# A change to a kernel

A Trainium2 kernel in raw Bass. Each change is traced through the code before it is run; then its result is given, and at the end why.

## The inputs

From the reference program:

~~~python
kernel_name = 'mk_decoder_preln_d1_seqx_r4_f1fa40'
~~~

The reference program's inputs, by name, type and shape:

~~~text
x: float32 [8, 256, 512]
ctx_2048: float32 [8, 256, 512]
mask_Bx1x2048_fk1: float32 [8, 1, 512]
L0_attn_W_qkv: float32 [8192, 512]
L0_attn_W_z: float32 [4096, 512]
L0_attn_W_b: float32 [32, 512]
L0_attn_W_a: float32 [32, 512]
L0_attn_conv_w: float32 [8192, 1, 4]
L0_attn_dt_bias: float32 [32]
L0_attn_A_log: float32 [32]
L0_attn_norm_w: float32 [128]
L0_attn_W_out: float32 [512, 4096]
L0_xattn_Wq: float32 [256, 256]
L0_xattn_bq: float32 [256]
L0_xattn_Wk: float32 [256, 256]
L0_xattn_bk: float32 [256]
L0_xattn_Wv: float32 [256, 256]
L0_xattn_bv: float32 [256]
L0_ffn_W1: float32 [2048, 512]
L0_ffn_W2: float32 [512, 2048]
L0_ffn_W3: float32 [2048, 512]
~~~

## The kernel

This version passes the check below. Parts that the changes do not touch are left out, as marked.

~~~python
from contextlib import ExitStack
import numpy as np
import concourse.bass as bass
from concourse import mybir
F32 = mybir.dt.float32
F32R = mybir.dt.float32r
F16 = mybir.dt.float16
ALU = mybir.AluOpType
ACT = mybir.ActivationFunctionType
AX_X = mybir.AxisListType.X
P = 128
BATCH, SEQ, HID = 8, 256, 512
TILES = BATCH * SEQ // P
TOK = BATCH * SEQ
KT = HID // P
HK, PV, TAPS = 16, 2, 4
NV = HK * PV
CHUNKS = 2 + 2 * PV
WIN = 512
NSEC = TOK // WIN
PIECES = CHUNKS + PV
RING = 4
LEVELS = 7
TRI = SEQ + P
LOG_EXP = "natural_log_exp_and_others"
# ... lines 26 to 28 left out
FH = 2048
FC = FH // P
HC = HID // (2 * BATCH)
class Section:
    def __init__(self, head, k):
        self.head, self.k = head, k
    def __add__(self, d):
        return Section(self.head, self.k + d)
    def is_first(self):
        return isinstance(self.head, int) and self.head * NSEC + self.k == 0
class Event:
    def __init__(self, sem, per_round):
        self.sem, self.n = sem, per_round
    def wait(self, eng, rnd, idx):
        if isinstance(rnd, Section):
            eng.wait_ge(self.sem, rnd.head * (NSEC * self.n) + (rnd.k * self.n + idx + 1))
        else:
            eng.wait_ge(self.sem, rnd * self.n + (idx + 1))
    def wait_before(self, eng, rnd):
        if isinstance(rnd, Section):
            if not rnd.is_first():
                self.wait(eng, rnd + -1, self.n - 1)
        elif not isinstance(rnd, int) or rnd > 0:
            eng.wait_ge(self.sem, rnd * self.n)
class Memory:
    def __init__(self, nc, ctx):
        self.nc, self.ctx = nc, ctx
    def sb(self, name, shape, dt=F32):
        return self.ctx.enter_context(self.nc.sbuf_tensor(name, shape, dt))
    def ps(self, name, shape=(P, 512), dt=F32):
        return self.ctx.enter_context(self.nc.psum_tensor(name, list(shape), dt))
    def sem(self, name):
# ... lines 61 to 68 stand in the diff
        lmask32 = m.sb("lmask32", [P, LEVELS, P])
        stats = m.sb("ln1_stats", [P, TILES, 6])
        mv = m.sb("ln1_mv", [P, TILES, 2])
        rstd = m.sb("ln1_rstd", [P, TILES])
        lnv = m.sb("ln1_lnv", [P, TILES])
        xn = [m.sb(f"ln1_xn{i}", [P, HID]) for i in range(QT)]
# ... lines 75 to 79 left out
        v = m.sb("gate_v", [P, TILES, NV])
        eb = m.sb("gate_eb", [P, TILES, NV])
        sp_ = m.sb("gate_sp", [P, TILES, NV])
# ... lines 83 to 91 stand in the diff
            "stats_done", "mv_done", "lnv_done", "rstd_done", "normed", "turned", "hi_done", "lo_done"))
        split, product, taken, gturned, copied, step, astep = (m.sem("gate_" + n) for n in (
            "wab_split", "product", "taken", "turned", "copied", "dve_step", "act_step"))
        rows_turned, rows_done, rows_out = (m.sem("gate_" + n) for n in ("rows_turned", "rows_done", "rows_out"))
        block = ctx.enter_context(nc.Block())
        @block.sync
        def _(sp):
            xv = a["x"].rearrange("b (c p) d -> p (b c) d", p=P)
            def load_x(r):
                sp.dma_start(x_all[:, QT * r:QT * (r + 1), :], xv[:, QT * r:QT * (r + 1), :]).then_inc(x_in[r], 16)
# ... lines 102 to 105 left out
            sp.dma_start(gate_const[:, :, :], a["gate_const"]).then_inc(loaded, 16)
            sp.dma_start(small[:, 4:5], a["norm_w"]).then_inc(loaded, 16)
            load_x(2)
            load_x(3)
            sp.dma_start(lmask32[:, :, :], a["lmask"]).then_inc(loaded, 16)
            sp.dma_start(conv_w[:, :], a["conv_w"]).then_inc(loaded, 16)
            sp.wait_ge(rows_done, NSEC)
# ... lines 113 to 115 left out
            sp.wait_ge(loaded, 64)
        @block.tensor
        def _(pe):
            def turn_tokens(r):
                for i in range(QT):
                    pe.wait_ge(normed, QT * r + i + 1)
                    if r:
                        pe.wait_ge(lo_done, QT * (r - 1) + i + 1)
# ... lines 124 to 126 left out
            def gate_products(r):
                pe.wait_ge(lo_done, QT * (r + 1))
# ... lines 129 to 225 left out
        def _(act):
            def deviations(r):
                o = slice(QT * r, QT * (r + 1))
                act.wait_ge(mv_done, QT * (r + 1))
                act.activation(lnv[:, o], mv[:, o, 1], ACT.Ln, bias=cols["ln_eps"]).then_inc(lnv_done, 1)
# ... lines 231 to 238 left out
            def take(r):
                act.wait_ge(product, r + 1)
                act.activation(gt[:, r * WIN:(r + 1) * WIN], wide[r % 2][0:2 * NV, :], ACT.Copy).then_inc(taken, 1)
# ... lines 242 to 255 left out
            for j in range(2):
                act.wait_ge(gturned, 8 * (j + 1))
                act.activation(g[:, j * 8:(j + 1) * 8, :], bank[j][:, :].rearrange("p (i h) -> p i h", i=8),
# ... lines 259 to 261 left out
            act.wait_ge(loaded, 64)
# ... lines 263 to 265 left out
            act.wait_ge(astep, 3)
            act.activation(sp_[:, :, :], sp_[:, :, :], ACT.Ln, bias=cols["one"]).then_inc(astep, 1)
# ... lines 268 to 274 stand in the diff
        WIDE = 5
        WC = KT * P
        KEY, QUERY, VALUE, GATE = 0, 1, 2, 2 + PV
# ... lines 278 to 292 stand in the diff
        beta_diag = m.sb("beta_diag", [P, NM, TRI + 2])
        dec = m.sb("decays", [P, NM, TRI + 2])
        a_t = m.sb("a_t", [P, NM, TRI])
        b_t = m.sb("b_t", [P, NM, TRI])
        a_n = m.sb("i_minus_a", [P, 2, NM * P], F16)
        ez16 = [e[:, :].bitcast(F16) for e in ez]
        W = NM * P
        H = W // 2
# ... lines 301 to 319 stand in the diff
        for name, n in dict(
                pj=4, cin=4, c3=4, cv=12, pz=2, ez=2, zc=2, e1=2, lz=2, rz=2, sz=2,
                beta_s=1, bd=8, conv_t=1,
                ksq=1, kssp=1, kss=1, kln=1, krn=1, kn=1, kq=4, dec=4,
                vt=2, vc=2, vr=1, at=4, bt=4, an=2, u0=2, t0=2,
                xp=2 * LEVELS - 2, xm=2 * (WIDE - 1), xa=6, tu=2 * LEVELS - 2, tc=2 * LEVELS - 2, uc=2,
                d0p=2, d0=2, rd0=2, rp=2, res=2, dp2=2, delta=2, cp=1, rhs1=1, rhs1r=1,
                op=2, osq=2, oss=2, oln=2, ors=2, g1=2, g2=2, ghi=2, glo=2, y=4, yadd=4).items():
# ... lines 328 to 349 left out
        def pe_project(pe, t, bp, j, hk_w, s, lo, hi):
            if lo == 0:
# ... lines 352 to 360 left out
                elif not s.is_first():
                    E["yadd"].wait(pe, s + -1, j - 2)
# ... lines 363 to 368 left out
                mm.then_inc(E["pj" if j < GATE else "pz"].sem, 1)
# ... lines 370 to 373 left out
        def pe_kq(pe, t, i):
# ... lines 375 to 380 left out
            bank, right, o = kq_bank[i], (kn, cv[QUERY])[i // 2], (i % 2) * SEQ
# ... lines 382 to 393 left out
        def pe_out_norms(pe, s, p, more):
            E["osq"].wait(pe, s, p)
            if more:
                E["at"].wait(pe, s + 1, 3)
            pe.matmul(sum_bank[p][:, :], ones, osq[p][:, :], start=True, stop=True).then_inc(E["oss"].sem, 1)
        def pe_y(pe, s, hk, i, bank_read, lo=0, hi=3 * PV):
            if i == 0 and lo == 0:
                E["ghi"].wait(pe, s, 1)
                E["glo"].wait(pe, s, 1)
                w_split.wait(pe, hk, PIECES - 1)
            if lo == 0:
                if i < 2:
                    E[bank_read[0]].wait(pe, bank_read[1], bank_read[2] + i)
                else:
                    E["yadd"].wait(pe, s, i - 2)
            for n in range(lo, hi):
                p = n // 3
                a, b = ((g_hi, wo_hi), (g_hi, wo_lo), (g_lo, wo_hi))[n % 3]
                mm = pe.matmul(pj[i % 2][:, :], a[p][:, i * P:(i + 1) * P], b[:, p, :], start=(n == 0),
                               stop=(n == 3 * PV - 1))
            if hi == 3 * PV:
                mm.then_inc(E["y"].sem, 1)
# ... lines 416 to 430 left out
            mm.then_inc(E["xp"].sem, 1)
# ... lines 432 to 454 left out
        def pe_section(pe, s, bp, hk, prev, nxt, first, more):
# ... lines 456 to 502 left out
            E["d0"].wait(pe, s, 0)
            pe_group(pe, xp[1], lambda q: a_t[:, q, 0:P], d0[:, :].bitcast(F32), "rp")
            proj(GATE, lo=4, hi=8)
            E["res"].wait(pe, s, 0)
# ... lines 507 to 517 left out
            E["d0"].wait(pe, s, 1)
            pe_group(pe, xp[1], lambda q: a_t[:, q, SEQ:TRI], d0[:, :].bitcast(F32), "rp")
            proj(GATE + 1, 1)
            E["res"].wait(pe, s, 1)
# ... lines 522 to 527 left out
            for p in range(PV):
                for bl in range(2):
# ... lines 530 to 533 left out
                    mm = pe.matmul(xp[p][:, o + P:o + SEQ], delta[1][:, mat(q)],
                                   b_t[:, q, SEQ:TRI], start=False, stop=True, skip_group_check=True)
                mm.then_inc(E["op"].sem, 1)
        def pe_prologue(pe):
            first = Section(0, 0)
            for j in range(GATE):
                if j == VALUE + 1:
                    pe_norms(pe, first)
                pe_project(pe, first, 0, j, 0, None, 0, 3 * KT)
# ... lines 543 to 553 stand in the diff
                E["cv"].wait_before(act, t)
            else:
                E["cv"].wait(act, t, (j - 2) * 3 + 2)
            (E["kq"], E["kq"], E["vt"], E["vt"])[j].wait_before(act, t)
            E["conv_t"].wait(act, t, 0)
            act.activation(cin[j % 2][:, :, TAPS - 1:],
                           pj[j % 2][:, :].rearrange("p (b t) -> p b t", b=2), ACT.Copy)\
               .then_inc(E["cin"].sem, 1)
            act.activation(cv[j][:, :], pj[j % 2][:, :], ACT.Copy,
                           scale=conv_t[:, j * TAPS + TAPS - 1:(j + 1) * TAPS])\
               .then_inc(E["c3"].sem, 1)
        def act_gate(act, s, p):
            E["pz"].wait(act, s, p)
            E["sz"].wait_before(act, s)
            act.activation(ez[p][:, :], pj[p][:, :], ACT.Exp, scale=-1.0).then_inc(E["ez"].sem, 1)
            E["g2"].wait_before(act, s)
            act.activation(sz[p][:, :], pj[p][:, :], ACT.Copy).then_inc(E["zc"].sem, 1)
        def act_sigmoid(act, s, p):
            E["e1"].wait(act, s, p)
            act.activation(ez[p][:, :], ez[p][:, :], ACT.Ln).then_inc(E["lz"].sem, 1)
            E["lz"].wait(act, s, p)
            act.activation(ez[p][:, :], ez[p][:, :], ACT.Exp, scale=-1.0).then_inc(E["rz"].sem, 1)
        def act_square(act, t, s):
# ... lines 577 to 579 left out
            act.activation(ksq[:, :], cv[KEY][:, :], ACT.Square).then_inc(E["ksq"].sem, 1)
        def act_norm_guard(act, t):
            E["kssp"].wait(act, t, 0)
            E["kn"].wait_before(act, t)
            act.activation(krn[:, :], ms[0][:, :], ACT.Relu, bias=cols["minus_floor"]).then_inc(E["kss"].sem, 1)
        def act_norms(act, t):
            E["kss"].wait(act, t, 0)
            act.activation(krn[:, :], krn[:, :], ACT.Ln, scale=SS_SCALE, bias=cols["ss_floor"]).then_inc(E["kln"].sem, 1)
            E["kln"].wait(act, t, 0)
            act.activation(krn[:, :], krn[:, :], ACT.Exp, scale=-0.5, bias=cols["half_ln_scale"])\
               .then_inc(E["krn"].sem, 1)
        def act_out_norms(act, s, p):
            E["oss"].wait(act, s, p)
            act.activation(gat[p][:, :], sum_bank[p][:, :], ACT.Ln, scale=1.0 / P, bias=cols["rms_eps"])\
               .then_inc(E["oln"].sem, 1)
            E["oln"].wait(act, s, p)
            act.activation(gat[p][:, :], gat[p][:, :], ACT.Exp, scale=-0.5).then_inc(E["ors"].sem, 1)
        def act_out_squares(act, s):
            for p in range(PV):
                E["op"].wait(act, s, p)
                act.activation(osq[p][:, :], xp[p][:, :], ACT.Square).then_inc(E["osq"].sem, 1)
        def act_round_gated(act, s, p):
            E["g2"].wait(act, s, p)
            act.activation(g_hi[p][:, :], gat[p][:, :], ACT.Copy).then_inc(E["ghi"].sem, 1)
        def act_section(act, s, bp, hk, prev, nxt, first, more):
# ... lines 605 to 660 left out
            act.activation(d0[:, :], xp[0][:, :], ACT.Copy).then_inc(E["d0"].sem, 1)
# ... lines 662 to 669 left out
            act.activation(d0[:, :], xp[0][:, :], ACT.Copy).then_inc(E["d0"].sem, 1)
# ... lines 671 to 684 left out
        def act_x(act, s, lv, c):
            E["xp"].wait(act, s, 2 * (lv - 1) + c)
# ... lines 687 to 700 left out
        def act_prologue(act):
# ... lines 702 to 705 left out
            for q in range(NM):
# ... lines 707 to 710 left out
            act_conv(act, first, VALUE)
            act_norm_guard(act, first)
            act_norms(act, first)
# ... lines 714 to 725 stand in the diff
               .then_inc(E["beta_s"].sem, 1)
        def dve_conv_weights(dve, t, hk):
            E["cv"].wait_before(dve, t)
            E["c3"].wait_before(dve, t)
            dve.tensor_scalar(conv_t[:, :], conv_w[:, bass.ds(hk * (GATE * TAPS), GATE * TAPS)], 1.0, None, ALU.mult)\
               .then_inc(E["conv_t"].sem, 1)
        def dve_conv(dve, t, j, between=()):
            for tap in (2, 1, 0):
# ... lines 734 to 740 left out
                dve.scalar_tensor_tensor(out=out, in0=cin[j % 2][:, :, tap:tap + SEQ],
                                         scalar=conv_t[:, j * TAPS + tap:j * TAPS + tap + 1], in1=out,
                                         op0=ALU.mult, op1=ALU.add).then_inc(E["cv"].sem, 1)
                if between and tap:
                    between[2 - tap]()
        def dve_gate(dve, s, p):
            E["ez"].wait(dve, s, p)
            dve.tensor_scalar(ez[p][:, :], ez[p][:, :], 2.0 ** 63, 1.0, ALU.min, ALU.add).then_inc(E["e1"].sem, 1)
        def dve_normed(dve, t):
            E["krn"].wait(dve, t, 0)
            dve.tensor_tensor(kn[:, :], cv[KEY][:, :], krn[:, :], ALU.mult).then_inc(E["kn"].sem, 1)
        def dve_decays(dve, t, q):
# ... lines 753 to 756 left out
            dve.tensor_tensor_scan(dec[:, i, :], dec[:, i, :], beta_diag[:, i, :], 0.0, ALU.mult, ALU.add).then_inc(E["dec"].sem, 1)
# ... lines 758 to 773 left out
        def dve_gated_rest(dve, s, p):
            E["ghi"].wait(dve, s, p)
            dve.tensor_tensor(g_lo[p][:, :], gat[p][:, :], g_hi[p][:, :].bitcast(F32), ALU.subtract)\
                .then_inc(E["glo"].sem, 1)
# ... lines 778 to 790 left out
        def dve_gated(dve, s):
            for p in range(PV):
                E["ors"].wait(dve, s, p)
                dve.scalar_tensor_tensor(out=gat[p][:, :], in0=xp[p][:, :], scalar=cols["norm_w"], in1=gat[p][:, :],
                                         op0=ALU.mult, op1=ALU.mult).then_inc(E["g1"].sem, 1)
            for p in range(PV):
                E["g1"].wait(dve, s, p)
                E["sz"].wait(dve, s, p)
                dve.tensor_tensor(gat[p][:, :], gat[p][:, :], sz[p][:, :], ALU.mult).then_inc(E["g2"].sem, 1)
        def dve_y(dve, s, bp, i):
            E["y"].wait(dve, s, i)
            E["yadd"].wait_before(dve, s)
            dve.tensor_tensor(y_all[:, 4 * bp + i, :], y_all[:, 4 * bp + i, :], pj[i % 2][:, :],
                              ALU.add).then_inc(E["yadd"].sem, 1)
# ... lines 805 to 815 left out
            dve.tensor_tensor(res[:, :], v_t[:, c, :], xp[1][:, :], ALU.subtract).then_inc(E["res"].sem, 1)
        def dve_section(dve, s, bp, hk, prev, nxt, first, more):
# ... lines 818 to 865 left out
            dve.tensor_tensor(delta[0], tp[:, :], d0[:, :].bitcast(F32), ALU.add).then_inc(E["delta"].sem, 1)
# ... lines 867 to 869 left out
            dve.tensor_tensor(v_r[:, :], v_t[:, 1, :], up[:, :], ALU.subtract).then_inc(E["rhs1r"].sem, 1)
            dve.tensor_tensor(v_t[:, 1, :], v_t[:, 1, :], up[:, :], ALU.subtract).then_inc(E["rhs1"].sem, 1)
# ... lines 872 to 880 left out
            dve.tensor_tensor(delta[1], tp[:, :], d0[:, :].bitcast(F32), ALU.add).then_inc(E["delta"].sem, 1)
# ... lines 882 to 886 left out
        def dve_prologue(dve):
# ... lines 888 to 893 left out
            for q in range(NM):
# ... lines 895 to 898 left out
            dve_normed(dve, first)
            dve_conv(dve, first, VALUE + 1)
# ... lines 901 to 913 stand in the diff
                    nxt = (hk, bp + 1) if bp < NSEC - 1 else None if last else (hk + 1, 0)
                    section(eng, Section(hk, bp), bp, hk, prev, nxt, first, not last)
# ... lines 916 to 922 stand in the diff
                    w_split.wait(sp, hk, j - RING)
                elif hk:
                    w_split.wait(sp, hk - 1, j + PIECES - RING)
                sp.dma_start(w_raw[:, j % RING, :], w_d[hk, j]).then_inc(w_loaded[j % RING].sem, 16)
        def load_decays(sp, hk, bp):
            if hk or bp:
                E["at"].wait(sp, hk * NSEC + bp - 1, 3)
                E["bt"].wait(sp, hk * NSEC + bp - 1, 3)
# ... lines 931 to 933 left out
            sp.dma_start(dec[:, :, 1:SEQ + 1], rows.to_broadcast([P, NM, SEQ])).then_inc(rows_in.sem, 16)
            sp.dma_start(dec[:, :, SEQ + 2:], rows[:, :, P:].to_broadcast([P, NM, P])).then_inc(rows_in.sem, 16)
# ... lines 936 to 947 left out
        def pool_silu(pool, s, p):
            E["rz"].wait(pool, s, p)
            pool.tensor_tensor(sz[p][:, :], sz[p][:, :], ez[p][:, :], ALU.mult).then_inc(E["sz"].sem, 1)
        @block.gpsimd
        def _(pool):
# ... lines 953 to 957 left out
            for x in x_l[0] + x_l[1]:
                pool.tensor_copy(by_mat(x[:, :]), ident16.unsqueeze(1).to_broadcast([P, NM, P])).then_inc(ones_set, 1)
# ... lines 960 to 977 stand in the diff
UNITS = 2 * BATCH
NEG = 1e6
# ... lines 980 to 986 stand in the diff
        rstd = m.sb("x_rstd", [P, TILES])
        stats = m.sb("x_stats", [P, TILES, 6])
# ... lines 989 to 991 left out
        wq, wk, wv = (m.sb(n, [P, 2, XS]) for n in ("wq", "wk", "wv"))
        bqk = m.sb("bqk", [P, 2, 2])
        bv = m.sb("bv", [P, XS])
        sel = m.sb("sel", [4, 2])
        mcol = m.sb("mask_col", [P, BATCH, 4])
        tn = m.sb("target", [P, 2, HID])
        src = m.sb("source", [P, 2, HID])
        mbp = m.sb("mask_prep", [P, HID])
        mbq = m.sb("mask_quarter", [P, HID])
# ... lines 1001 to 1005 left out
        qk_full = [m.sb(n, [P, HID]) for n in ("q_full", "k_full")]
        qk_hi = [m.sb(n, [P, HID], F32R) for n in ("q_hi", "k_hi")]
        qk_lo = [m.sb(n, [P, HID], F32R) for n in ("q_lo", "k_lo")]
        vsb = m.sb("v_sb", [P, 4, P])
        qs = [m.sb(f"q_stack{i}", [K_ROWS, HH, HID], F32R) for i in range(2)]
        ks = [m.sb(f"k_stack{i}", [K_ROWS, HH, HID], F32R) for i in range(2)]
        vz = [m.sb(f"v_placed{i}", [P, 4, HH, 2 * XD]) for i in range(2)]
        half = m.sb("x_half", [P, 2])
        RP = 8
        pt = m.sb("probs", [P, RP, HID])
# ... lines 1016 to 1035 stand in the diff
            s1=STEPS, rm=STEPS, mt=4, mxh=4, mxl=4, mr0=64, mr1=64, sw=64, s2=STEPS, ex=STEPS,
            av=SETS, oc=2, dt=1, rc=1, rt=1, rx=1, mix=3, o=1, x=1, hw0=16, hw1=16, hp=1, hc=1, hb=8, hhi=1, hlo=1, hst=32).items()}
        loaded, zeroed, ones_in, blank, blank_odd = (m.sem("x_" + n) for n in ("loaded", "zeroed", "ones_in", "blank", "blank_odd"))
        block = ctx.enter_context(nc.Block())
        def is_first(u):
            return isinstance(u, int) and u == 0
        def batches(eng, start, unit):
            start(eng)
# ... lines 1044 to 1046 left out
        def _(sp):
            def weights(pairs, done):
                for dst, key in pairs:
                    sp.dma_start(dst, a[key]).then_inc(done, 16)
            def ones_row(f):
                sp.dma_start(ks[f][R_MAX:R_MAX + 2, :, :].bitcast(F32).rearrange("r h (q t) -> r (h q) t", t=P),
                             cols["ones"][0:2, :].unsqueeze(1).to_broadcast([2, HH * 4, P])).then_inc(ones_in, 16)
            def load(b, first):
                if not first:
                    E["pv"].wait(sp, b * 2 - 1, 0)
                    E["full"].wait(sp, b * 2 - 1, 1)
                sp.dma_start(src[:, :, :], a["ctx"][b]).then_inc(E["src"].sem, 32)
                sp.dma_start(mr4[:, :], a["mask"][b].to_broadcast([4, HID])).then_inc(E["mr4"].sem, 16)
            def load_mask(b):
                if b:
                    E["full"].wait(sp, b * 2 - 1, 1)
                sp.dma_start(mbp[:, :], a["mask"][b].to_broadcast([P, HID])).then_inc(E["mb"].sem, 16)
# ... lines 1064 to 1068 left out
            def stack(u, f, e, before):
                if before is not None:
                    E["s2"].wait(sp, before, 16 * e + 15)
                elif u:
                    E["s1"].wait(sp, 0, 16 * e)
# ... lines 1074 to 1081 left out
            def stack_masks(b, f, e):
                done = E["st0"] if e == 0 else E["st1"]
                E["mst"].wait(sp, b, 1)
                for side, dst in ((0, qs[f]), (1, ks[f])):
                    sp.dma_start(dst[R_MASK:R_MASK + 4, QD * e:QD * (e + 1), :].bitcast(F32),
                                 mst[:, side, :].bitcast(F32).unsqueeze(1).to_broadcast([4, QD, HID]))\
# ... lines 1088 to 1092 left out
            def store_down(u):
                E["hlo"].wait(sp, u, 0)
                for i, part in enumerate((h_hi, h_lo)):
# ... lines 1096 to 1104 stand in the diff
                stack(0, 0, 0, None)
                sp.wait_ge(blank, 2)
                stack_masks(0, 0, 0)
# ... lines 1108 to 1117 left out
                sp.dma_start(had[:, :], a["consts"][:, 2 * P:3 * P]).then_inc(loaded, 16)
# ... lines 1119 to 1188 left out
                      start=True, stop=True).then_inc(E["s1"].sem, 1)
        def pe_turn_max(pe, u, g):
# ... lines 1191 to 1197 left out
            pe.transpose(turn[0:8, 0:P], mx[g % 2][:, :], cols["ident"]).then_inc(E["mt"].sem, 1)
        def pe_scores(pe, u, f, n):
# ... lines 1200 to 1207 left out
            pe.matmul(s2[n % 2][:, :], ks[f][:, h, st * P:(st + 1) * P], qs[f][:, h, :],
                      start=True, stop=True).then_inc(E["s2"].sem, 1)
        def pe_values(pe, u, f, k):
# ... lines 1211 to 1219 left out
            mm.then_inc(E["av"].sem, 1)
        def pe_denominators(pe, u, t):
            if t == 0:
                E["oc"].wait(pe, u, 1)
            for e in range(2):
                c = 16 * (1 - e)
                mm = pe.matmul(turn[:, 2 * P + t * HH + e:2 * P + (t + 1) * HH:2], nb[e][:, t * P:(t + 1) * P],
                               cols["ident"][:, c:P:32], start=(t == 0 and e == 0), stop=(t == 3 and e == 1),
# ... lines 1228 to 1230 left out
        def pe_spread(pe, u, t):
            if t == 0:
                E["rt"].wait(pe, u, 0)
            mm = pe.matmul(pb[:, t * P:(t + 1) * P], rt[:, t, :, :].rearrange("p h d -> p (h d)"), cols["ident"],
                           start=(t == 0), stop=(t == 3), skip_group_check=True)
# ... lines 1236 to 1249 stand in the diff
                    pe_turn_max(pe, 0, n // 8 - 1)
            pe.wait_ge(ones_in, 32)
            pe.wait_ge(zeroed, 2)
# ... lines 1253 to 1299 left out
        def act_max(act, u, g):
# ... lines 1301 to 1305 left out
            act.activation(mxh[g % 2][:, :], turn[0:8, 0:P], ACT.Copy, scale=-1.0).then_inc(E["mxh"].sem, 1)
# ... lines 1307 to 1313 left out
        def act_out(act, u, e):
            E["av"].wait(act, u, 4 * e + 3)
            E["dt"].wait_before(act, u)
            E["mix"].wait_before(act, u)
            act.activation(nb[e][:, :], av[e][:, :], ACT.Copy).then_inc(E["oc"].sem, 1)
        def act_down_weights(act, u):
            E["hp"].wait(act, u, 0)
            E["hlo"].wait_before(act, u)
            act.activation(h_buf[0][:, :], pb[:, :], ACT.Copy, scale=float(np.float32(1 / np.sqrt(FH))))\
               .then_inc(E["hc"].sem, 1)
        def act_rstd(act, lo, hi):
            act.wait_ge(mv_done, hi)
            act.activation(lnv[:, lo:hi], mv[:, lo:hi, 1], ACT.Ln, bias=cols["ln_eps"]).then_inc(lnv_done, 1)
            act.wait_ge(lnv_done, 1 if lo == 0 else 2)
            act.activation(rstd[:, lo:hi], lnv[:, lo:hi], ACT.Exp, scale=-0.5).then_inc(rstd_done, 1)
        def act_blank(act, t):
            act.activation(t[R_MASK:, :, :].rearrange("p h (q t) -> p (h q) t", t=P),
# ... lines 1331 to 1340 stand in the diff
            act_rstd(act, 2, TILES)
            for g in range(3):
                act_max(act, 0, g)
                act_max_rows(act, 0, 0, g)
        def act_unit(act, u, b, f, has1, has2):
            for n in range(STEPS):
# ... lines 1347 to 1350 left out
                E["s2"].wait(act, u, n)
                if n >= 8 and n % 4 == 0:
                    E["av"].wait(act, u, n // 4 - 2)
                elif n in (0, 4) and not is_first(u):
                    E["av"].wait(act, u - 1, SETS - 2 + n // 4)
                act.activation(pt[:, n % RP, :], s2[n % 2][:, :], ACT.Exp).then_inc(E["ex"].sem, 1)
# ... lines 1357 to 1367 left out
                    act_max_rows(act, u + 1, 1 - f, n // 8 - 1)
            if not has1:
# ... lines 1370 to 1376 stand in the diff
                dve.bn_stats(stats[:, i, :], x_all[:, i, :]).then_inc(stats_done, 1)
# ... lines 1378 to 1383 stand in the diff
                E["pq"].wait(dve, b * 2 - 1, 0)
                E["full"].wait(dve, b * 2 - 1, 0)
            for c in range(2):
                i = b * 2 + c
# ... lines 1388 to 1395 stand in the diff
            if i == 0:
                E["mbq"].wait(dve, b, 0)
            dve.scalar_tensor_tensor(out=qk_full[i][:, :], in0=pb[:, :], scalar=bqk[:, i, f:f + 1],
                                     in1=(mbq, mbp)[i][:, :], op0=ALU.add, op1=ALU.mult).then_inc(E["full"].sem, 1)
        def dve_source_values(dve, u, f):
            E["pv"].wait(dve, u, 0)
            E["vz"].wait_before(dve, u)
            dve.tensor_tensor(vsb[:, :, :], pb[:, :].rearrange("p (s d) -> p s d", s=4),
                              bv[:, f * P:(f + 1) * P].unsqueeze(1).to_broadcast([P, 4, P]), ALU.add)\
               .then_inc(E["vsb"].sem, 1)
        def dve_maximum(dve, u, n):
            g, i = n // 8, n % 8
            E["s1"].wait(dve, u, n)
# ... lines 1409 to 1412 left out
            dve.reduce_max(mx[g % 2][:, i:i + 1], s1[n % 2][:, :], AX_X).then_inc(E["rm"].sem, 1)
        def dve_max_rest(dve, u, g):
            E["mxh"].wait(dve, u, g)
            dve.scalar_tensor_tensor(out=mxl[g % 2][:, :], in0=turn[0:8, 0:P], scalar=-1.0, in1=mxh[g % 2][:, :].bitcast(F32),
                                     op0=ALU.mult, op1=ALU.subtract).then_inc(E["mxl"].sem, 1)
        def dve_recip(dve, u):
            E["dt"].wait(dve, u, 0)
            E["rt"].wait_before(dve, u)
            dve.reciprocal(rc[:, :, :], turn[:, 2 * P:2 * P + 4 * HH].rearrange("p (t h) -> p t h", h=HH)).then_inc(E["rc"].sem, 1)
        def dve_out(dve, u):
            E["rx"].wait(dve, u, 0)
            E["mix"].wait(dve, u, 2)
            dve.tensor_tensor(rd[:, :], nm[:, :], pb[:, :], ALU.mult).then_inc(E["o"].sem, 1)
# ... lines 1426 to 1438 stand in the diff
                if n in (10, 18, 26):
                    dve_max_rest(dve, 0, n // 8 - 1)
        def dve_unit(dve, u, b, f, has1, has2):
            for n in range(STEPS):
# ... lines 1443 to 1459 left out
                if n == 16 and u >= 2:
                    E["x"].wait(dve, u - 2, 0)
                    dve.bn_stats(out_stats[:, u - 2, :], x_all[:, u - 2, :]).then_inc(out_stats_done, 1)
# ... lines 1463 to 1470 left out
        def pool_mask(pool, b, first):
            E["mr4"].wait(pool, b, 15)
            if not first:
                E["st0"].wait_before(pool, b * 2)
                E["st1"].wait_before(pool, b * 2)
            pool.tensor_scalar(mval[:, 0, :], mr4[:, :], -NEG, None, ALU.mult).then_inc(E["mval"].sem, 1)
            pool.tensor_scalar(mval[:, 1, :], mr4[:, :], -1.0, 1.0, ALU.mult, ALU.add).then_inc(E["mval"].sem, 1)
            for i in range(2):
                E["mval"].wait(pool, b, i)
                pool.tensor_copy(mhi[:, i, :], mval[:, i, :]).then_inc(E["mhi"].sem, 1)
            for i in range(2):
                E["mhi"].wait(pool, b, i)
                pool.tensor_scalar(mhi_s[:, i, :], mhi[:, i, :].bitcast(F32), sel[:, i:i + 1], None, ALU.mult)\
                    .then_inc(E["mhs"].sem, 1)
            for i in range(2):
                E["mhs"].wait(pool, b, i)
                pool.tensor_tensor(mst[:, i, :], mval[:, i, :], mhi_s[:, i, :], ALU.subtract)\
                    .then_inc(E["mst"].sem, 1)
# ... lines 1489 to 1493 left out
        def pool_values(pool, u, b, f, before):
            E["vsb"].wait(pool, u, 0)
            if before is not None:
                E["av"].wait(pool, before, SETS - 1)
# ... lines 1498 to 1503 left out
        def pool_mix(pool, u):
            E["oc"].wait(pool, u, 1)
            E["o"].wait_before(pool, u)
            pool.tensor_scalar(nm[:, :], nb[0][:, :], half[:, 0:1], None, ALU.mult).then_inc(E["mix"].sem, 1)
            E["x"].wait_before(pool, u)
            pool.tensor_scalar(rd[:, :], nb[1][:, :], half[:, 1:2], None, ALU.mult).then_inc(E["mix"].sem, 1)
            E["mix"].wait(pool, u, 1)
            pool.tensor_tensor(nm[:, :], nm[:, :], rd[:, :], ALU.add).then_inc(E["mix"].sem, 1)
        def pool_recip(pool, u):
            E["rc"].wait(pool, u, 0)
            E["rx"].wait_before(pool, u)
            pool.tensor_tensor(rt[:, :, :, :], rc[:, :, :].unsqueeze(3).to_broadcast([P, 4, HH, XD]),
                               mcol[:, u // 2, :].unsqueeze(2).unsqueeze(3).to_broadcast([P, 4, HH, XD]), ALU.mult)                .then_inc(E["rt"].sem, 1)
        def pool_down_weights(pool, u):
            E["hc"].wait(pool, u, 0)
            for lv in range(4):
# ... lines 1520 to 1523 left out
                for i in range(2):
                    pool.tensor_tensor(dst_[:, :, i, :], src_[:, :, 0, :], src_[:, :, 1, :],
                                       (ALU.add, ALU.subtract)[i]).then_inc(E["hb"].sem, 1)
            E["hb"].wait(pool, u, 7)
            E["hst"].wait_before(pool, u)
            pool.tensor_copy(h_hi[:, :], h_buf[0][:, :]).then_inc(E["hhi"].sem, 1)
            E["hhi"].wait(pool, u, 0)
            pool.tensor_tensor(h_lo[:, :], h_buf[0][:, :], h_hi[:, :].bitcast(F32), ALU.subtract)\
                .then_inc(E["hlo"].sem, 1)
        def pool_final(pool, u):
            E["o"].wait(pool, u, 0)
# ... lines 1535 to 1547 stand in the diff
            pool_values(pool, 0, 0, 0, None)
            for i in range(2):
                pool_rest(pool, 1, i)
# ... lines 1551 to 1570 left out
def feed_forward(nc, x_all, cols, xh, xl, wd_hi, wd_lo, wd_in, load_down, a, stats, stats_done, out_v):
    with ExitStack() as ctx:
# ... lines 1573 to 1589 left out
        E = {n: m.event("f_" + n, k) for n, k in dict(gp=FG, lp=FG, sg=FG, hid=FG, hhi=FG, hlo=FG, down=FG,
                                                      out=4).items()}
# ... lines 1592 to 1596 left out
        def _(sp):
            def load(g, pieces):
                for j in pieces:
                    if j >= 2:
                        w_split.wait(sp, g, 2 * (j - 2) + 1)
                    elif g:
                        w_split.wait(sp, g - 1, 2 * (j + 2 * FG - 2) + 1)
                    sp.dma_start(raw[:, j % 2, :], a["f_w13"][g * (2 * FG) + j]).then_inc(w_loaded[j % 2].sem, 16)
# ... lines 1605 to 1735 left out
        def _(dve):
# ... lines 1737 to 1749 left out
            def hidden(r, c):
# ... lines 1751 to 1756 left out
                dve.tensor_tensor(hid[:, :], lp[c % 2][:, :], sg[:, :], ALU.mult).then_inc(E["hid"].sem, 1)
# ... lines 1758 to 1766 left out
            for i in range(TILES - 2, TILES):
                dve.bn_stats(stats[:, i, :], x_all[:, i, :]).then_inc(stats_done, 1)
# ... lines 1769 to 1790 left out
def build(nc, a):
    with ExitStack() as ctx:
        m = Memory(nc, ctx)
        y_all = m.sb("x_all", [P, TILES, HID])
        consts = m.sb("consts", [P, P])
        small = m.sb("small", [P, 8])
        ones = m.sb("ones", [P, P])
        out_stats = m.sb("ln3_stats", [P, TILES, 6])
# ... lines 1799 to 1804 stand in the diff
            cols.update(ident16=ident16[:, :])
            xh = ma.sb("xh", [P, KT, TOK], F32R)
            xl = ma.sb("xl", [P, KT, TOK], F32R)
            beta = ma.sb("beta", [P, TILES, NV])
            conv_w = ma.sb("conv_w", [P, HK * 4 * TAPS])
            decay_rows = nc.dram_tensor("decay_by_head", [NSEC, NV, WIN], F32).ap()
            lmask = ma.sb("lmask", [P, P], F16)
            half_mask = ma.sb("half_mask", [P, LEVELS - 1, P // 2], F16)
# ... lines 1813 to 1824 stand in the diff
            wd_lo = mf.sb("wd_lo", [P, 2 * BATCH, FC, HC], F32R)
            wd_in = [mf.event(f"wd_in{g}", 32) for g in range(FC // FG)]
            def load_down(sp, g):
                for i, part in enumerate((wd_hi, wd_lo)):
                    sp.dma_start(part[:, :, g * FG:(g + 1) * FG, :].bitcast(F32),
                                 down_parts[i].rearrange("p u (c j) -> p u c j", j=HC)[:, :, g * FG:(g + 1) * FG, :])\
                        .then_inc(wd_in[g].sem, 16)
            xh = mf.sb("fxh", [P, KT, TOK], F32R)
            xl = mf.sb("fxl", [P, KT, TOK], F32R)
            feed_forward(nc, y_all, cols, xh, xl, wd_hi, wd_lo, wd_in, load_down, a, out_stats, out_stats_done, out_v)
def host_layout(i):
# ... lines 1836 to 1841 left out
    lmask = [((r[:, None] >> l) % 2 == 1) & ((r[None, :] >> l) == (r[:, None] >> l) - 1) | (ident > 0)
             for l in range(LEVELS)]
    lmask = np.stack([lmask[0].T] + lmask[1:], 1)
# ... lines 1845 to 1849 left out
    w_in = np.ascontiguousarray(w.transpose(0, 1, 4, 3, 2)).reshape(HK, CHUNKS, P, KT * P)
# ... lines 1851 to 1855 left out
    w_in = np.concatenate([w_in, w_out], 1)
# ... lines 1857 to 1859 left out
    d = dict(x=i["x"], consts=np.concatenate([ident, mgt, had, full.astype(f)], 1),
             lmask=lmask.astype(f), w_in=w_in, conv_w=conv, w_ab=w_ab, gate_const=gate_const,
# ... lines 1862 to 1889 left out
~~~

## The check

Each version is built for the chip and then run in the instruction-level simulator with its race detector on. The run must end, and the outputs must be finite and agree with the reference within bounds. A version can fail by a data race, a semaphore race, a deadlock, NaN or inf, wrong values, a read of memory that it has not written, or a refusal by the build. The simulator fills memory that was never written with NaN and refuses most reads of bytes that still belong to an earlier tile. The race detector takes semaphore waits and drains, with what follows from them, as order. Queue order serves between TensorE's matmuls and transposes, except in the row-tile case below; on another engine it does not order a compute instruction's write after an earlier compute instruction's read, whatever the distance. It also counts as data races, when nothing orders them, two engines on one PSUM bank and 32-partition quadrant, reads included; two matmuls from different row tiles of one tiling mode into one bank and quadrant; and two Pool instructions in which different Q7 cores both read or both write the same 16 partitions, the cores being counted from each operand's start partition. A wait on an engine's compute instruction covers its earlier compute instructions. Most reads of SBUF or PSUM bytes last written under another tensor's name are refused, padding included.

## Change 1, to the kernel above

~~~diff
--- before.py
+++ after.py
@@ -61,8 +61,25 @@
         return self.nc.alloc_semaphore(name)
     def event(self, name, per_round=1):
         return Event(self.sem(name), per_round)
+class Kept:
+    def __init__(self, m):
+        self.wo_hi = m.sb("wo_hi", [P, PV, HID], F32R)
+        self.wo_lo = m.sb("wo_lo", [P, PV, HID], F32R)
+        self.ez = [m.sb(f"exp_z{p}", [P, WIN]) for p in range(PV)]
+        self.sz = [m.sb(f"silu_z{p}", [P, WIN]) for p in range(PV)]
+        self.ksq = m.sb("square", [P, WIN])
+        self.krn = m.sb("rnorm", [P, WIN])
+        self.kn = m.sb("k_normed", [P, WIN])
+        self.u_f = m.sb("u_final", [P, 2, 2 * PV * P], F32R)
+        self.d0 = m.sb("delta_first", [P, 2 * PV * P], F32R)
+        self.res = m.sb("residual", [P, 2 * PV * P], F32R)
+        self.banks = [m.ps(f"bank{i}") for i in range(8)]
+class Last:
+    def __init__(self, silu, squares, norms, rounds, sums, products, gated, rest, add):
+        self.silu, self.squares, self.norms, self.rounds, self.sums = silu, squares, norms, rounds, sums
+        self.products, self.gated, self.rest, self.add = products, gated, rest, add
 def opening(nc, a, x_all, cols, consts, small, ones, ident16, lmask, half_mask, conv_w, gate_const, xh, xl, beta,
-            decay_rows):
+            decay_rows, kept):
     with ExitStack() as ctx:
         m = Memory(nc, ctx)
         QT = WIN // P
@@ -83,9 +100,7 @@
         ea = m.sb("gate_ea", [P, NV])
         gt = m.sb("gate_by_channel", [2 * NV, TOK])
         decay = m.sb("gate_log_decay", [P, TILES, NV])
-        turn = [m.ps(f"ln1_bank{i}") for i in range(QT)]
-        bank = [m.ps(f"gate_bank{i}") for i in range(2)]
-        wide = [m.ps(f"gate_wide{i}") for i in range(2)]
+        turn, bank, wide = kept.banks[0:QT], kept.banks[QT:QT + 2], kept.banks[QT + 2:QT + 4]
         x_in = [m.sem(f"x_in{i}") for i in range(NSEC)]
         ident_in, wab_in, loaded, made = (m.sem(n) for n in ("ident_in", "wab_in", "const_loaded", "const_made"))
         stats_done, mv_done, lnv_done, rstd_done, normed, turned, hi_done, lo_done = (m.sem("ln1_" + n) for n in (
@@ -268,7 +283,7 @@
             for r in range(NSEC):
                 act.wait_ge(rows_turned, (r + 1) * WIN // P)
                 act.activation(gt[0:NV, r * WIN:(r + 1) * WIN], (wide + bank)[r][0:NV, :], ACT.Exp).then_inc(rows_done, 1)
-def delta_net(nc, y_all, xh, xl, w_d, conv_w, cols, lmask, half_mask, beta, decay_rows):
+def delta_net(nc, y_all, xh, xl, w_d, conv_w, cols, lmask, half_mask, beta, decay_rows, kept):
     with ExitStack() as ctx:
         m = Memory(nc, ctx)
         NM = 2 * PV
@@ -278,15 +293,10 @@
         w_raw = m.sb("w_raw", [P, RING, WC])
         w_hi = m.sb("w_hi", [P, CHUNKS, WC], F32R)
         w_lo = m.sb("w_lo", [P, CHUNKS, WC], F32R)
-        wo_hi = m.sb("wo_hi", [P, PV, HID], F32R)
-        wo_lo = m.sb("wo_lo", [P, PV, HID], F32R)
+        wo_hi, wo_lo = kept.wo_hi, kept.wo_lo
         cin = [m.sb(f"conv_in{i}", [P, 2, SEQ + TAPS - 1]) for i in range(2)]
         cv = [m.sb(f"conv_{n}", [P, WIN]) for n in ("k", "q", "v0", "v1")]
-        ez = [m.sb(f"exp_z{p}", [P, WIN]) for p in range(PV)]
-        sz = [m.sb(f"silu_z{p}", [P, WIN]) for p in range(PV)]
-        ksq = m.sb("square", [P, WIN])
-        krn = m.sb("rnorm", [P, WIN])
-        kn = m.sb("k_normed", [P, WIN])
+        ez, sz, ksq, krn, kn = kept.ez, kept.sz, kept.ksq, kept.krn, kept.kn
         v_t = m.sb("v_tok", [P, 2, NM * P])
         v_r = m.sb("rhs_rounded", [P, NM * P], F32R)
         tu0 = m.sb("t_and_u0", [P, 2 * NM * P], F16)
@@ -301,19 +311,15 @@
         pair = [tu0[:, :], ez16[1][:, 0:2 * W]]
         t_i, u_i = [x[:, 0:W] for x in pair], [x[:, W:2 * W] for x in pair]
         x_l = [[m.sb(f"x_l{c}_{lv}", [P, W], F16) for lv in range(1, LEVELS)] for c in range(2)]
-        u_f = m.sb("u_final", [P, 2, NM * P], F32R)
-        d0 = m.sb("delta_first", [P, NM * P], F32R)
-        res = m.sb("residual", [P, NM * P], F32R)
+        u_f, d0, res = kept.u_f, kept.d0, kept.res
         beta_s = m.sb("beta_section", [P, 4, PV])
         conv_t = m.sb("conv_w_section", [P, GATE * TAPS])
         delta = [v_t[:, c, :] for c in range(2)]
         g_hi, g_lo = [u_f[:, p, :] for p in range(PV)], [d0, res]
         osq = [ksq, kn]
         gat = [krn, ksq]
-        pj = [m.ps(f"pj{i}") for i in range(2)]
-        xp = [m.ps(f"xp{i}") for i in range(2)]
-        tp, up = m.ps("tp"), m.ps("up")
-        ms = [m.ps(f"ms{i}") for i in range(2)]
+        pj, xp, ms = kept.banks[0:2], kept.banks[2:4], kept.banks[6:8]
+        tp, up = kept.banks[4:6]
         tu_bank = (tp, ms[1])
         kq_bank, sum_bank = (ms[0], ms[1], up, ms[0]), (tp, ms[1])
         E = {}
@@ -543,11 +549,6 @@
             E["kss"].wait(pe, first, 0)
             for i in range(4):
                 pe_kq(pe, first, i)
-        def pe_epilogue(pe, s, hk):
-            for p in range(PV):
-                pe_out_norms(pe, s, p, False)
-            for i in range(4):
-                pe_y(pe, s, hk, i, ("zc", s, 0))
         def act_conv(act, t, j):
             E["pj"].wait(act, t, j)
             if j < 2:
@@ -714,12 +715,6 @@
             act_conv(act, first, VALUE + 1)
             for j in range(RING, PIECES):
                 act_weights(act, 0, j)
-        def act_epilogue(act, s, hk):
-            act_out_squares(act, s)
-            for p in range(PV):
-                act_out_norms(act, s, p)
-            for p in range(PV):
-                act_round_gated(act, s, p)
         def dve_beta(dve, s, bp, hk):
             E["bd"].wait_before(dve, s)
             dve.tensor_scalar(beta_s[:, :, :], beta[:, 4 * bp:4 * bp + 4, bass.ds(hk * PV, PV)], 1.0, None, ALU.mult)\
@@ -901,13 +896,7 @@
             for b in range(2):
                 for c in range(2):
                     dve_a(dve, first, b, c)
-        def dve_epilogue(dve, s, hk):
-            dve_gated(dve, s)
-            for p in range(PV):
-                dve_gated_rest(dve, s, p)
-            for i in range(4):
-                dve_y(dve, s, NSEC - 1, i)
-        def run(eng, prologue, section, epilogue):
+        def run(eng, prologue, section):
             def head(hk, first, last):
                 for bp in range(NSEC):
                     prev = (hk, bp - 1) if bp else None if first else (hk - 1, NSEC - 1)
@@ -916,7 +905,6 @@
             prologue(eng)
             for hk in range(HK):
                 head(hk, hk == 0, hk == HK - 1)
-            epilogue(eng, Section(HK - 1, NSEC - 1), HK - 1)
         def load_weights(sp, hk, pieces):
             for j in pieces:
                 if j >= RING:
@@ -960,18 +948,29 @@
             for hk in range(HK):
                 for bp in range(NSEC):
                     s = hk * NSEC + bp
-                    for p in range(PV):
-                        pool_silu(pool, s, p)
+                    if s < HK * NSEC - 1:
+                        for p in range(PV):
+                            pool_silu(pool, s, p)
         @block.scalar
         def _(act):
             act.preload_act_table_set(LOG_EXP)
-            run(act, act_prologue, act_section, act_epilogue)
+            run(act, act_prologue, act_section)
         @block.tensor
         def _(pe):
-            run(pe, pe_prologue, pe_section, pe_epilogue)
+            run(pe, pe_prologue, pe_section)
         @block.vector
         def _(dve):
-            run(dve, dve_prologue, dve_section, dve_epilogue)
+            run(dve, dve_prologue, dve_section)
+        s = Section(HK - 1, NSEC - 1)
+        return Last(silu=lambda pool, p: pool_silu(pool, HK * NSEC - 1, p),
+                    squares=lambda act: act_out_squares(act, s),
+                    norms=lambda act, p: act_out_norms(act, s, p),
+                    rounds=lambda act, p: act_round_gated(act, s, p),
+                    sums=lambda pe, p: pe_out_norms(pe, s, p, False),
+                    products=lambda pe, i: pe_y(pe, s, HK - 1, i, ("zc", s, 0)),
+                    gated=lambda dve: dve_gated(dve, s),
+                    rest=lambda dve, p: dve_gated_rest(dve, s, p),
+                    add=lambda dve, i: dve_y(dve, s, NSEC - 1, i))
 XS, XH, XD = 256, 16, 16
 HH = XH // 2
 QD = HH // 2
@@ -980,7 +979,7 @@
 LEAD = 30
 STEPS, SETS = 4 * HH, HH
 R_MASK, R_MAX, K_ROWS = 4 * XD, P - 2, P
-def cross_attention(nc, x_all, cols, a, down_parts, out_stats, out_stats_done):
+def cross_attention(nc, x_all, cols, a, down_parts, out_stats, out_stats_done, kept, last):
     with ExitStack() as ctx:
         m = Memory(nc, ctx)
         mv = m.sb("x_mv", [P, TILES, 2])
@@ -1016,20 +1015,16 @@
         mx = [m.sb(f"row_max{i}", [P, 8]) for i in range(2)]
         mxh = [m.sb(f"neg_max_hi{i}", [8, P], F32R) for i in range(2)]
         mxl = [m.sb(f"neg_max_lo{i}", [8, P], F32R) for i in range(2)]
-        nb = [m.sb(f"av_out{e}", [P, HID]) for e in range(2)]
-        nm = m.sb("numerators", [P, HID])
-        rd = m.sb("attended", [P, HID])
+        nb, (nm, rd) = kept.ez, kept.sz
         rc = m.sb("recip_den", [P, 4, HH])
         rt = m.sb("recip_masked", [P, 4, HH, XD])
         had = m.sb("had", [P, P])
         h_raw = [m.sb(f"had_raw{i}", [P, FC * HC]) for i in range(2)]
-        h_buf = [m.sb(f"had_buf{i}", [P, FC * HC]) for i in range(2)]
+        h_buf = [kept.krn, kept.kn]
         h_hi, h_lo = (m.sb(n, [P, FC * HC], F32R) for n in ("had_hi", "had_lo"))
         parts_d = nc.dram_tensor("qk_parts", [2, 2, 2, P, HID], F32).ap()
-        s2 = [m.ps(f"s2_{i}") for i in range(2)]
-        s1 = [m.ps(f"s1_{i}") for i in range(2)]
-        av = [m.ps(f"av{e}") for e in range(2)]
-        pb, turn = m.ps("prep"), m.ps("turn")
+        s2, av = kept.banks[0:2], kept.banks[2:4]
+        s1, (pb, turn) = [kept.banks[4], kept.banks[7]], kept.banks[5:7]
         E = {n: m.event("x_" + n, k) for n, k in dict(
             tn=2, src=32, mb=16, mr4=16, mbq=1, mval=2, mhi=2, mhs=2, mst=2,
             pq=1, pk=1, pv=1, full=2, hi=2, lo=2, vsb=1, vz=2, st0=16 * 10, st1=16 * 10,
@@ -1096,9 +1091,10 @@
                     sp.dma_start(down_parts[i, :, u, :], part[:, :].bitcast(F32)).then_inc(E["hst"].sem, 16)
             def start():
                 weights(((wq[:, :, :], "x_wq"), (bqk[:, :, :], "x_bqk"), (wk[:, :, :], "x_wk")), first_in)
+                load(0, True)
+                weights(((sel[:, :], "x_sel"),), loaded)
                 load_mask(0)
-                load(0, True)
-                weights(((wv[:, :, :], "x_wv"), (bv[:, :], "x_bv"), (sel[:, :], "x_sel"), (mcol[:, :, :], "mask_col"),
+                weights(((wv[:, :, :], "x_wv"), (bv[:, :], "x_bv"), (mcol[:, :, :], "mask_col"),
                          (half[:, :], "x_half")), loaded)
                 for side in range(2):
                     parts(0, 0, side)
@@ -1236,14 +1232,20 @@
             if t == 3:
                 mm.then_inc(E["rx"].sem, 1)
         def pe_start(pe):
+            for p in range(PV):
+                last.sums(pe, p)
             pe.wait_ge(first_in, 16 * 3)
             pe_queries(pe, 0, 0, 0)
             pe_keys(pe, 0, 0, 0)
+            last.products(pe, 0)
             pe.wait_ge(loaded, 16 * 5)
             pe_source_values(pe, 0, 0)
+            last.products(pe, 1)
             E["vsb"].wait(pe, 0, 0)
             pe_queries(pe, 1, 0, 1)
+            last.products(pe, 2)
             pe_keys(pe, 1, 0, 1)
+            last.products(pe, 3)
             for n in range(LEAD):
                 pe_pass1(pe, 0, 0, n)
                 if n in (9, 17, 25):
@@ -1331,10 +1333,15 @@
                            cols["ones"][R_MASK:, :].unsqueeze(1).to_broadcast([P - R_MASK, HH * 4, P]), ACT.Copy,
                            scale=0.0).then_inc(blank_odd, 1)
         def act_start(act):
+            last.squares(act)
             act_rstd(act, 0, 2)
-            act_blank(act, qs[1])
+            for p in range(PV):
+                last.norms(act, p)
+            for p in range(PV):
+                last.rounds(act, p)
             for i in range(2):
                 act_part(act, 0, i)
+            act_blank(act, qs[1])
             act_blank(act, ks[1])
             for i in range(2):
                 act_part(act, 1, i)
@@ -1370,7 +1377,6 @@
                 act_out(act, u, 1)
         @block.scalar
         def _(act):
-            act.preload_act_table_set(LOG_EXP)
             batches(act, act_start, act_unit)
         def dve_stats(dve, lo, hi):
             for i in range(lo, hi):
@@ -1378,6 +1384,9 @@
             dve.wait_ge(stats_done, hi)
             for i in range(lo, hi):
                 dve.bn_aggr(mv[:, i, :], stats[:, i, :]).then_inc(mv_done, 1)
+        def dve_mask(dve, b):
+            E["mb"].wait(dve, b, 15)
+            dve.tensor_scalar(mbq[:, :], mbp[:, :], 0.25, None, ALU.mult).then_inc(E["mbq"].sem, 1)
         def dve_target(dve, b, first):
             dve.wait_ge(rstd_done, 1 if first else 2)
             if not first:
@@ -1388,8 +1397,8 @@
                 dve.tensor_scalar(tn[:, c, :], x_all[:, bass.ds(i, 1), :].rearrange("p a b -> p (a b)"),
                                   mv[:, bass.ds(i, 1), 0], rstd[:, bass.ds(i, 1)], ALU.subtract, ALU.mult)\
                    .then_inc(E["tn"].sem, 1)
-            E["mb"].wait(dve, b, 15)
-            dve.tensor_scalar(mbq[:, :], mbp[:, :], 0.25, None, ALU.mult).then_inc(E["mbq"].sem, 1)
+            if not first:
+                dve_mask(dve, b)
         def dve_masked(dve, u, b, f, i):
             E[("pq", "pk")[i]].wait(dve, u, 0)
             E["lo"].wait_before(dve, u)
@@ -1426,13 +1435,21 @@
         def dve_start(dve):
             dve_stats(dve, 0, 2)
             dve_target(dve, 0, True)
+            last.gated(dve)
+            dve_mask(dve, 0)
             dve.wait_ge(first_in, 16 * 3)
-            for i in range(2):
-                dve_masked(dve, 0, 0, 0, i)
+            dve_masked(dve, 0, 0, 0, 0)
+            for p in range(PV):
+                last.rest(dve, p)
+            dve_masked(dve, 0, 0, 0, 1)
+            last.add(dve, 0)
             dve.wait_ge(loaded, 16 * 5)
             dve_source_values(dve, 0, 0)
-            for i in range(2):
-                dve_masked(dve, 1, 0, 1, i)
+            last.add(dve, 1)
+            dve_masked(dve, 1, 0, 1, 0)
+            last.add(dve, 2)
+            dve_masked(dve, 1, 0, 1, 1)
+            last.add(dve, 3)
             dve_stats(dve, 2, TILES)
             for n in range(LEAD):
                 dve_maximum(dve, 0, n)
@@ -1535,13 +1552,15 @@
             pool.tensor_tensor(x_all[:, u, :], x_all[:, u, :], rd[:, :], ALU.add).then_inc(E["x"].sem, 1)
         @block.gpsimd
         def _(pool):
+            for p in range(PV):
+                last.silu(pool, p)
+            pool.wait_ge(loaded, 16 * 5)
+            pool_mask(pool, 0, True)
             for t in (qs[0], ks[0]):
                 pool.memset(t[R_MASK:, :, :].bitcast(F32), 0.0).then_inc(blank, 1)
             pool.wait_ge(blank, 2)
             for i in range(2):
                 pool_rest(pool, 0, i)
-            pool.wait_ge(loaded, 16 * 5)
-            pool_mask(pool, 0, True)
             for f in range(2):
                 pool.memset(vz[f][:, :, :, :], 1.0).then_inc(zeroed, 1)
             pool.wait_ge(zeroed, 2)
@@ -1799,6 +1818,10 @@
         cols = dict(ident=consts[:, 0:P], ones=ones[:, :], ln_eps=small[:, 0:1], rms_eps=small[:, 1:2], one=small[:, 2:3],
                     half_ln_scale=small[:, 3:4], norm_w=small[:, 4:5], minus_floor=small[:, 5:6], ss_floor=small[:, 6:7])
         out_v = a["out"].rearrange("b (c p) d -> p (b c) d", p=P)
+        out_stats_done = m.sem("ln3_stats_done")
+        down_parts = nc.dram_tensor("down_parts", [2, P, 2 * BATCH, FC * HC], F32).ap()
+        both = ctx.enter_context(ExitStack())
+        kept = Kept(Memory(nc, both))
         with ExitStack() as attn:
             ma = Memory(nc, attn)
             ident16 = ma.sb("ident16", [P, P], F16)
@@ -1813,12 +1836,11 @@
             gate_const = ma.sb("gate_const", [P, 2, NV])
             with nc.cleanup_on_exit():
                 opening(nc, a, y_all, cols, consts, small, ones, ident16, lmask, half_mask, conv_w, gate_const, xh, xl, beta,
-                        decay_rows)
-            delta_net(nc, y_all, xh, xl, a["w_in"], conv_w, cols, lmask, half_mask,
-                      beta, decay_rows)
-        out_stats_done = m.sem("ln3_stats_done")
-        down_parts = nc.dram_tensor("down_parts", [2, P, 2 * BATCH, FC * HC], F32).ap()
-        cross_attention(nc, y_all, cols, a, down_parts, out_stats, out_stats_done)
+                        decay_rows, kept)
+            last = delta_net(nc, y_all, xh, xl, a["w_in"], conv_w, cols, lmask, half_mask,
+                             beta, decay_rows, kept)
+        cross_attention(nc, y_all, cols, a, down_parts, out_stats, out_stats_done, kept, last)
+        both.close()
         with ExitStack() as ffn:
             mf = Memory(nc, ffn)
             wd_hi = mf.sb("wd_hi", [P, 2 * BATCH, FC, HC], F32R)
~~~

### Trace

1. The diff, in order.
- `Kept` holds wo_hi/wo_lo, ez, sz, ksq, krn, kn, u_f, d0, res and 8 PSUM banks. `Last` holds closures.
- `opening` takes turn = banks 0-3, bank = 4-5, wide = 6-7.
- `delta_net` takes its tensors from `kept`: pj = 0,1; xp = 2,3; tp = 4; up = 5; ms = 6,7.
- The epilogue pieces go. Pool skips the last silu. `Last` is returned.
- `cross_attention` takes nb = ez, nm/rd = sz, h_buf = krn/kn, s2 = 0,1, av = 2,3, s1 = 4,7, pb = 5, turn = 6.
- SP moves `load(0, True)` and x_sel ahead of `load_mask(0)`.
- `pe_start`, `act_start`, `dve_start` and the Pool start interleave the old epilogue. `dve_mask` is split out of `dve_target`.
- `build` moves one semaphore and `down_parts` up, opens `both` and closes it before the FFN.

2. Do the closures touch freed memory? They use osq = ksq, kn; gat = krn, ksq; g_hi = u_f; g_lo = d0, res; sz, ez, wo_hi/wo_lo, xp, pj, sum_bank = (bank 4, bank 7), ones and y_all. All are in `kept` or in the outer context. The names do not change between writer and reader.

3. Shapes of the reuse. h_buf needs FC*HC = 16*32 = 512 columns and krn/kn are [P, 512] F32. nb, nm and rd are [P, 512] F32 as well. Every bank is (P, 512) F32. These match.

4. Space. kept = 8192 (wo) + 8192 (ez, sz) + 6144 + 4096 (u_f) + 4096 (d0, res) = 30720 bytes. The total inside `delta_net` is unchanged. `cross_attention` drops nb, nm, rd and h_buf (12288), so it grows by 18432. Printed tensors there give roughly 203 KB, with lines 989-991 and 1001-1005 left out. The total cannot be formed. `delta_net` already allocates about 227 KB by its printed lines, so the limit in force is above 208 KiB. No finding, but some risk.

5. Deadlock over the new start order? ACT: squares wait `op`, already counted at the block boundary. `act_rstd(0, 2)` waits mv_done, which DVE gives first. PE: sums(p) wait osq p, giving oss p; ACT norms follow. DVE: target waits rstd_done 1, then gated waits ors p and sz p; Pool's silus come first and wait only rz. ACT rounds wait g2. PE queries need tn, then DVE masked(0) needs pq, then `rest` gives glo 0,1. PE keys precede products(0), which waits ghi and glo. DVE masked(1) needs pk, then add(0) needs y 0. No circle up to here.

6. The later trips: PE source_values, products(1), then `vsb` wait. DVE gives vsb before add(1). PE queries(1), products(2) needs yadd 0, keys(1), products(3) needs yadd 1. DVE add(1) comes right after vsb, then masked needs pq 1, and add(2) needs y 2. All are reachable.

7. `loaded`: sel, wv, bv, mask_col and half are 5 DMAs = 80, matching `16 * 5` on PE, DVE and Pool. Pool now waits for it before the blanks, while SP waits `blank` only after issuing these loads. No circle.

8. Banks 4 and 7: the sums write, ACT norms read, then s1 writes both in `pe_pass1`. Products(0) waited ghi 1, an ACT instruction after the norms. By the stated cover rule this orders the reads first. Banks 0 and 1: the last add reads bank 1 (i = 3). Scores write s2 only after LEAD = 30 pass-1 steps, whose maxima on DVE come after the adds. Bank 5 (up): its DVE readers precede `tn`; its ACT users precede osq.

9. SBUF reuse. pool_mix writes sz[0] as nm after `oc`, which follows ACT out and the PE values, themselves behind DVE work after gated. gat[1] = ksq is rewritten after oss 1, which covers the PE read of ksq by sum 0. g_lo into d0/res waits ghi, and ghi follows PE's sums. These hold.

10. x_all beside the adds. Question: what separates the late adds from the statistics that read their tiles? `dve_y(dve, s, NSEC - 1, i)` writes `y_all[:, 4 * bp + i, :]`, tiles 12, 13, 14, 15. `dve_stats(0, 2)` and target touch only tiles 0 and 1, so running them before the adds is right. Next comes `last.add(dve, 3)` and directly `dve_stats(dve, 2, TILES)`, whose loop runs `dve.bn_stats(stats[:, i, :], x_all[:, i, :])` with no wait until `dve.wait_ge(stats_done, hi)` after the loop.

11. Tile by tile. Tile 12: products(2) waits yadd 0, then keys(1) gives pk, awaited by masked(1, .., 1). Covered. Tile 13: products(3) waits yadd 1 and add(3) waits y 3. Covered. Tile 14: add(2) increments yadd, yet PE waits only `i - 2`, that is 0 and 1, and `E["yadd"].wait_before(dve, s)` counts only up to the previous section. Nothing waits for add(2). Tile 15: nothing waits for add(3). bn_stats(14) and bn_stats(15) therefore read bytes that the same engine wrote, with no semaphore wait between that covers the write.

12. Does queue order close it? The Trainium skill's VectorE page states that the pipeline flush does not make a same-engine read after write safe without a semaphore, though it also says that one intervening op removes the stale data it measured. Here 13 bn_stats lie between add(3) and bn_stats(15), so the values would probably be right. The check, however, takes waits and drains as order, and between compute instructions of one engine it grants queue order only to TensorE's matmuls and transposes, the row-tile case apart. The old code had the block boundary between epilogue and statistics; that boundary is gone for these adds. The kernel's other same-engine reads printed here carry waits, such as `E["g1"].wait(dve, s, p)` and `E["mbq"].wait(dve, b, 0)`.

13. Remaining places. mbq: `dve_masked` still waits mbq for i = 0. PE's use of the target's `tn` in lines 1119 to 1188 is left out. The ACT table preload stands from the earlier block.

14. Weighing. Deadlock, semaphore counts and bank reuse close. The unordered pair add(2)/add(3) against bn_stats(14)/bn_stats(15) exists on every schedule and involves no unseen line. The residual doubt is whether the detector accepts a same-engine read after write at such distance. The forecast is a data race on x_all.

Verdict before the run: it fails with a data race (chance of passing: 36 in 100).

### Result

The version failed with a data race.

~~~text
RaceCondition: Single-core race (core 0)
READ(x_all) without proper synchronization with prior op WRITE(x_all) which is DVE instruction #4002, but this READ is only synchronized with DVE instructions through #4001.
Prior Instruction I-48873 : DVE TensorTensor wait:S[e_yadd]>=252 out=[dt.float32@x_all_set+7168:[[8192, 128], [1, 512]]] in=[dt.float32@x_all_set+7168:[[8192, 128], [1, 512]], dt.float32@bank0_set:[[512, 128], [1, 512]]] op=AluOpType.add  update:S[e_yadd]++1
Current Instruction I-48892 : DVE BNStats out=[dt.float32@x_stats_set+84:[[96, 128], [1, 6]]] in=[dt.float32@x_all_set+7168:[[8192, 128], [1, 512]]]  update:S[x_stats_done]++1
~~~

## Trying a fix

Step 11 found it: offset 7168 is 14 * 512, tile 14, written from bank0 by `last.add(dve, 2)`, instruction #4002; its wait of 252 counts only earlier sections. DVE must wait for its own `yadd` before `dve_stats(dve, 2, TILES)`; a wait inside `add` mends tile 15 as well.

~~~diff
--- before.py
+++ after.py
@@ -971,5 +971,5 @@
                     gated=lambda dve: dve_gated(dve, s),
                     rest=lambda dve, p: dve_gated_rest(dve, s, p),
-                    add=lambda dve, i: dve_y(dve, s, NSEC - 1, i))
+                    add=lambda dve, i: (dve_y(dve, s, NSEC - 1, i), E["yadd"].wait(dve, s, i)))
 XS, XH, XD = 256, 16, 16
 HH = XH // 2
~~~

The four waits ask for 253 to 256, since 15 * 16 + 3 * 4 + i + 1 is the count that each add itself completes, so none can deadlock. All four adds are then ordered before the statistics, and no memory is added. The remaining risk is a second race that this one hid, such as a reused bank or `kept` tensor reached through left-out lines; the printed waits suggest none. Chance of passing: 80 in 100.

The patched version passed the check.

The pass confirms that waits on `yadd` close both late pairs; the patched version was not run on a chip. They are real order on the add's own count, so the fault is cured, but with more order than needed: the wait after `last.add(dve, 3)` covers the earlier adds, so the other three are not needed. The run shows no second race, and the printed code shows no other place to mend.

## Why change 1 failed

The deciding rule is the check's: waits and drains are order, and between compute instructions of one engine queue order serves only TensorE's matmuls and transposes, the row-tile case apart. Before the change, the end of `delta_net`'s own block separated the adds from the statistics.

The Trainium skill's VectorE page asks for a semaphore on a same-engine read after write, but measured no stale data after one intervening op. Here 14 compute instructions intervene, so likely only the checker objects; not run on a chip.

The trace in hindsight. The forecast was right. Steps 10 and 11 decided it by following each tile's `yadd` count, and they hold. The failing run confirms tile 14; its message does not name the pair of `add(3)` and tile 15, and no run tested that pair alone.

Step 12's count of 13 `bn_stats` (tiles 2 to 14) recounts correctly. Step 14's doubt, whether distance on the DVE queue satisfies the detector for a read after a write, is settled: it does not. The space doubt of step 4 is settled too, since the build went through.

The patched version's pass also bears out steps 5 to 9 as far as the check reaches: no deadlock and no race on the reused banks and tensors. Step 4's total and step 13's `tn` rested on left-out lines.

To carry over. When work is moved out of its own block to be interleaved on the same queue of an engine other than TensorE, find for each moved write a wait that covers its count before the next read of those bytes. Check the last trips separately, because a ring wait of the form `i - 2` leaves the final two uncovered.
